# A change to a kernel

A Trainium2 kernel in raw Bass. Each change is traced through the code before it is run; then its result is given, and at the end why.

## The inputs

From the reference program:

~~~python
kernel_name = 'mk_seq_preln_d1_jaxref_r4_332231'
_drawn_inputs = setup_inputs
def setup_inputs(seed: int=0):
    np.random.seed(seed)
    _w = jnp.asarray
    def _L0_attn_setup():
        import jax, jax.numpy as jnp
        import numpy as np
        B, S, QD = (2, 1024, 512)
        H, D = (32, 64)
        INNER = H * D
        key = jax.random.key(seed)
        ks = jax.random.split(key, 6)
        scale = 1.0 / np.sqrt(QD)
        return {'hidden_states': jax.random.normal(ks[0], (B, S, QD), dtype=jnp.float32), 'Wq': jax.random.normal(ks[1], (QD, INNER), dtype=jnp.float32) * scale, 'Wk': jax.random.normal(ks[2], (QD, INNER), dtype=jnp.float32) * scale, 'Wv': jax.random.normal(ks[3], (QD, INNER), dtype=jnp.float32) * scale, 'Wo': jax.random.normal(ks[4], (INNER, QD), dtype=jnp.float32) * (1.0 / np.sqrt(INNER)), 'bo': jax.random.normal(ks[5], (QD,), dtype=jnp.float32) * 0.01}
    _L0_attn_in = _L0_attn_setup()
    def _L0_ffn_setup():
        import jax, jax.numpy as jnp
        import numpy as np
        E, TOP_K, D, H = (8, 2, 512, 352)
        B, S = (2, 512)
        key = jax.random.key(seed)
        ks = jax.random.split(key, 8)
        x = jax.random.normal(ks[0], (B, S, D), dtype=jnp.float32)
        gate_w = jax.random.normal(ks[1], (E, D), dtype=jnp.float32) * (1.0 / np.sqrt(D))
        gate_b = jax.random.normal(ks[2], (E,), dtype=jnp.float32) * 0.01
        bias = jnp.zeros((E,), dtype=jnp.float32)
        w1 = jax.random.normal(ks[3], (E, H, D), dtype=jnp.float32) * (1.0 / np.sqrt(D))
        b1 = jax.random.normal(ks[4], (E, H), dtype=jnp.float32) * 0.01
        w2 = jax.random.normal(ks[5], (E, D, H), dtype=jnp.float32) * (1.0 / np.sqrt(H))
        b2 = jax.random.normal(ks[6], (E, D), dtype=jnp.float32) * 0.01
        return {'x': x, 'gate_w': gate_w, 'gate_b': gate_b, 'bias': bias, 'w1': w1, 'b1': b1, 'w2': w2, 'b2': b2}
    _L0_ffn_in = _L0_ffn_setup()
    _d = {'L0_attn_hidden_states': _L0_attn_in['hidden_states'], 'L0_attn_Wq': _L0_attn_in['Wq'], 'L0_attn_Wk': _L0_attn_in['Wk'], 'L0_attn_Wv': _L0_attn_in['Wv'], 'L0_attn_Wo': _L0_attn_in['Wo'], 'L0_attn_bo': _L0_attn_in['bo'], 'L0_ffn_gate_w': _L0_ffn_in['gate_w'], 'L0_ffn_gate_b': _L0_ffn_in['gate_b'], 'L0_ffn_bias': _L0_ffn_in['bias'], 'L0_ffn_w1': _L0_ffn_in['w1'], 'L0_ffn_b1': _L0_ffn_in['b1'], 'L0_ffn_w2': _L0_ffn_in['w2'], 'L0_ffn_b2': _L0_ffn_in['b2']}
    _x0 = _d['L0_attn_hidden_states']
    _d['L0_attn_hidden_states'] = jax.random.normal(jax.random.fold_in(jax.random.key(seed), 1), (1, 2048, 512), dtype=_x0.dtype)
    del _x0
    return _d
def setup_inputs(seed=0):
    import zlib
    import numpy as np
    out = dict(_drawn_inputs(seed))
    spreads = {'L0_ffn_bias': (0.0, 0.1)}
    factors = {'L0_ffn_b1': 8.0, 'L0_ffn_b2': 8.0}
    for name, (base, spread) in spreads.items():
        noise = np.random.default_rng([zlib.crc32(name.encode()), seed]).standard_normal(out[name].shape)
        drawn = base * np.exp(spread * noise) if base else spread * noise
        out[name] = jnp.asarray(drawn.astype(out[name].dtype))
    for name, factor in factors.items():
        out[name] = (out[name] * factor).astype(out[name].dtype)
    return out
~~~

## The kernel

This version passes the check below. Parts that the changes do not touch are left out, as marked.

~~~python
from contextlib import ExitStack
import concourse.bass as bass
from concourse import mybir
F32 = mybir.dt.float32
F32R = mybir.dt.float32r
BF16 = mybir.dt.bfloat16
F16 = mybir.dt.float16
I32 = mybir.dt.int32
U32 = mybir.dt.uint32
ALU = mybir.AluOpType
ACT = mybir.ActivationFunctionType
AX_X = mybir.AxisListType.X
ds = bass.ds
P = 128
T = 2048
D = 512
INNER = 2048
HD = 64
NT = T // P
FB = D // P
CW = 512
NC = INNER // CW
# ... lines 23 to 25 left out
E = 8
H = 352
EH = E * H
HB = 3
HR = H - 2 * P
W1T = EH // P
# ... lines 32 to 34 left out
KB = 1024
BASE = 16512
def block_kernel(nc, x, Wq, Wk, Wv, Wo, bo, gate_w, gate_b, gbias, w1, b1, w2, b2, out):
    xnT_dram = nc.dram_tensor("xnT_dram", (NT, P, D), F32, kind="Internal").ap()
    xn2_dram = nc.dram_tensor("xn2_dram", (T + P, D), F32, kind="Internal").ap()
    def sb(name, cols, at, dt=F32, parts=P):
        assert at + (2 if dt in (BF16, F16) else 4) * cols <= 229344 - BASE, name
        return nc.alloc_sbuf_tensor_at(name, [parts, cols], dt, offset=BASE + at)
    wk_hi = sb("wk_hi", FB * INNER, 0, F32R)
    wk_lo = sb("wk_lo", FB * INNER, 32 * KB, F32R)
    xn = sb("xn", NT * D, 64 * KB)
# ... lines 46 to 53 left out
    kacc = sb("kacc", INNER, 160 * KB)
# ... lines 55 to 84 left out
    M0 = 200 * KB
    ident = sb("ident", P, M0)
    ones = sb("ones", P, M0 + 512, F32R)
    bd_hi = sb("bd_hi", P, M0 + 1024, F32R)
    bd_lo = sb("bd_lo", P, M0 + 2048, F32R)
    bo_b = sb("bo_b", D, M0 + 3072)
    scores = sb("scores", E, M0 + 5120)
    top8 = sb("top8", E, M0 + 5152)
    topi8 = sb("topi8", E, M0 + 5184, U32)
    gb_b = sb("gb_b", E, M0 + 5760)
    gb2_b = sb("gb2_b", E, M0 + 5792)
# ... lines 96 to 101 stand in the diff
    nrm = sb("nrm", 3 * HC, M0 + 5952)
    top = sb("top", NT * E, M0 + 6048)
    topi = sb("topi", NT * E, M0 + 6560, U32)
    slot_token = sb("slot_token", TW, M0 + 7072, I32)
    slot_gate = sb("slot_gate", TW, M0 + 7232)
    tile_expert = sb("tile_expert", TW, M0 + 7392, I32)
    b1T = sb("b1T", HB * E, M0 + 7552)
    gidx = sb("gidx", 2, M0 + 7648, I32)
    sidx = sb("sidx", 2, M0 + 7680, I32)
    b2T = sb("b2T", FB * E, M0 + 7712)
    zero = sb("zero", D, 198 * KB)
    w1_hi = sb("w1_hi", FB * EH, 0, F32R)
    w1_lo = sb("w1_lo", FB * EH, 44 * KB, F32R)
    w2_hi = sb("w2_hi", E * HB * D, 88 * KB, F32R)
    w2_lo = sb("w2_lo", E * HB * D, 136 * KB, F32R)
    w1_at = [(n * KB) for n in (152, 154, 156, 158, 190, 192, 194, *range(104, 122, 2), 134, 136, 182, 184, 186, 188)]
    w1_in = [sb(f"w1_in{k}", D, w1_at[k]) for k in range(W1T)]
    W2C = H + 1
    w2_at = [156 * KB, 156 * KB + 5664, 156 * KB + 2 * 5664, 156 * KB + 3 * 5664, 122 * KB, 122 * KB + 5664,
             184 * KB, 184 * KB + 5664]
    w2_in = [sb(f"w2_in{e}", FB * W2C, w2_at[e]) for e in range(E)]
# ... lines 123 to 125 left out
    RH = 4
    row_hot = sb("row_hot", RH * P, M0 + 1024, F32R)
    slot_of = sb("slot_of", NT * E, M0 + 3072)
    prod = sb("prod", 2 * NT * E, M0 + 3584)
    mask = sb("mask", (NT + 1) * E, M0 + 4608, BF16)
    R1 = 138 * KB
# ... lines 132 to 137 stand in the diff
    k128 = sb("k128", NT, R2 + 192)
    tri8 = sb("tri8", E * E, R2 + 256)
    pad = sb("pad", 1, R2 + 512)
    iota_r = sb("iota_r", P, R2 + 544, F16)
    idp = sb("idp", 2 * NT, R2 + 800, F16)
    before = sb("before", P, R2 + 864, BF16)
# ... lines 144 to 152 left out
    h_in = sb("h_in", H, 188 * KB)
    hT = sb("hT", HB * P, 188 * KB + 1408)
    hT_hi = sb("hT_hi", HB * P, 190 * KB + 896, F32R)
    hT_lo = sb("hT_lo", HB * P, 192 * KB + 384, F32R)
    xg = sb("xg", 2 * D, 196 * KB)
    y = sb("y", 2 * D, M0 + 1024)
    with ExitStack() as ctx:
        def pb(name, n=1):
            return ctx.enter_context(nc.psum_tensor(name, [P, n * 512], F32))
        def sem(name):
            return ctx.enter_context(nc.semaphore(name))
        pA = pb("pA", 4)
# ... lines 165 to 170 stand in the diff
        gw_put = sem("gw_put")
# ... lines 172 to 174 left out
        s_wq = [sem(f"s_wq{i}") for i in range(NC)]
# ... lines 176 to 179 left out
        consts_ready = sem("consts_ready")
        bT_put = sem("bT_put")
        bT_ready = sem("bT_ready")
# ... lines 183 to 227 left out
        o_put = sem("o_put")
# ... lines 229 to 235 left out
        score_ready = sem("score_ready")
        dump_stored = sem("dump_stored")
# ... lines 238 to 246 left out
        b2_put = sem("b2_put")
# ... lines 248 to 258 stand in the diff
        table_ready = sem("table_ready")
        slots_ready = sem("slots_ready")
# ... lines 261 to 274 left out
        y_put = sem("y_put")
# ... lines 276 to 283 stand in the diff
            w = min(P, W2C - (k - W1T) % HB * P)
            return bank[0:w], w, w2_to[0:w, (k - W1T) * D:(k - W1T + 1) * D]
        WQ_SPLIT = ((2, 1), (2, 3), (3, 1), (3, 2))
        def start_q(project, pair, kv, m, put_q, put_qsT, split_wq, times):
# ... lines 288 to 313 left out
            put_q(3)
# ... lines 315 to 320 stand in the diff
        m_bank = lambda n: pA[:, 0:512] if isinstance(n, int) and n >= NP - 4 else pX[:, :]
        halves = lambda a: a[:, :].rearrange("p (a n) -> p a n", a=2)
        @block.sync
        def _(sp):
            def load_wk(c):
                sp.dma_start(wk_in[:, :].rearrange("p (f n) -> p f n", f=FB),
# ... lines 327 to 335 stand in the diff
            sp.dma_start(gb_b[:, :], gate_b.partition_broadcast(P)).then_inc(s_small, 16)
            sp.dma_start(gb2_b[:, :], gbias.partition_broadcast(P)).then_inc(s_small, 16)
            for c in range(1, NC):
                sp.wait_ge(wk_hi_ready, c)
                sp.wait_ge(wk_lo_ready, c)
                load_wk(c)
            def load_wq(c):
                sp.dma_start(wk_in[:, :].rearrange("p (f n) -> p f n", f=FB),
                             Wq[:, c * CW:(c + 1) * CW].rearrange("(f p) n -> p f n", p=P)).then_inc(s_wq[c], 16)
            def load_pair(n, b):
                sp.dma_start(wv_in[:, b * D:(b + 1) * D].rearrange("p (f n) -> p f n", f=FB),
# ... lines 347 to 350 left out
            sp.wait_ge(wk_hi_ready, NC)
            sp.wait_ge(wk_lo_ready, NC)
# ... lines 353 to 376 left out
            sp.dma_start(out[T:T + P, :], zero[:, :]).then_inc(dump_stored, 16)
            sp.dma_start(xn2_dram[T:T + P, :], zero[:, :]).then_inc(dump_stored, 16)
# ... lines 379 to 384 left out
            sp.wait_ge(wq_lo_ready, 2 * NC)
# ... lines 386 to 388 left out
            def tile_io(t):
                sp.wait_ge(xnT_hi_ready, t + (NC * NT + 2))
                sp.wait_ge(xnT_lo_ready, t + (NC * NT + 2))
# ... lines 392 to 409 left out
            sp.wait_ge(q_put, NC * NT)
# ... lines 411 to 421 left out
            sp.wait_ge(w_put, 4)
# ... lines 423 to 426 left out
            sp.wait_ge(w_put, W1T)
# ... lines 428 to 431 left out
            sp.wait_ge(dump_stored, 32)
        @block.gpsimd
        def _(pool):
            pool.memset(ident[:, :], 1.0).then_inc(pool_own, 1)
            pool.wait_ge(pool_own, 1)
            pool.affine_select(ident[:, :], ident[:, :], pattern=[[-1, P]], base=0, channel_multiplier=1,
                               compare_op=ALU.is_equal, fill=0.0).then_inc(ident_ready, 1)
            pool.memset(eps[:, :], EPS).then_inc(consts_ready, 1)
            pool.memset(f(ones[:, :]), 1.0).then_inc(consts_ready, 1)
            pool.memset(f(bd_hi[:, :]), 0.0).then_inc(consts_ready, 1)
            pool.memset(f(bd_lo[:, :]), 0.0).then_inc(consts_ready, 1)
            pool.wait_ge(bT_ready, 1)
            pool.memset(kacc[:, :], 0.0).then_inc(consts_ready, 1)
            pool.wait_ge(consts_ready, 5)
            linked = [0]
            def link(ins):
                linked[0] += 1
                ins.then_inc(pool_link, 1)
                pool.wait_ge(pool_link, linked[0])
            def add_k(c, n, b):
                acc = kacc[:, ds(c * CW, CW)]
# ... lines 453 to 460 left out
                pool.tensor_tensor(acc, acc, f(k_lo[:, b * CW:(b + 1) * CW]), ALU.add).then_inc(kacc_done, 1)
            def keep_xn(t, b):
                pool.wait_ge(xn_ready, t + 1)
                pool.tensor_copy(xn[:, ds(t * D, D)], xn_new[:, b * D:(b + 1) * D]).then_inc(xn_kept, 1)
            for t in range(4):
                keep_xn(t, t % 2)
            for b in range(2):
                keep_xn(4 + b, b)
                add_k(0, b, b)
            with pool.Fori(1, NT // 2 - 2) as p:
                for b in range(2):
                    keep_xn(2 * p + (4 + b), b)
# ... lines 473 to 476 left out
            with pool.Fori(1, NC) as c:
# ... lines 478 to 500 left out
            pool.wait_ge(dump_stored, 32)
            link(pool.iota(iota_r32[:, :], pattern=[[1, P]], base=0, channel_multiplier=0))
            pool.tensor_copy(iota_r[:, :], iota_r32[:, :]).then_inc(r_consts, 1)
# ... lines 504 to 511 left out
            pool.wait_ge(qs_ready, NC * NT)
            pool.wait_ge(o_put, NC * NT)
# ... lines 514 to 527 stand in the diff
                pool.tensor_copy(gidx[:, b:b + 1], slot_token[:, ds(i, 1)]).then_inc(gidx_ready, 1)
                pool.wait_ge(gidx_ready, i + 1)
                pool.nop(nofuse=True)
                pool.indirect_dma_start(xg[:, b * D:(b + 1) * D], None, xn2_dram,
                                        bass.IndirectOffsetOnAxis(gidx[:, b:b + 1].bitcast(U32), 0)).then_inc(s_g[b], 16)
            def add_out(i, b, first=False):
                if not first:
# ... lines 535 to 537 left out
                pool.wait_ge(sidx_ready, i + 1)
# ... lines 539 to 546 stand in the diff
            with pool.Fori(1, NS // 2 - 1) as h:
                for b in range(2):
                    gather(2 * h + (b + 2), b)
                    add_out(2 * h + (b - 1), 1 - b)
            gather(NS - 1, 0)
# ... lines 552 to 554 left out
        def _(act):
            def split_wk(c):
                act.wait_ge(s_wk, 16 * c + 16)
                for b in range(FB):
                    i = nc.scalar.copy(wk_hi[:, (c * FB + b) * CW:(c * FB + b + 1) * CW],
                                       wk_in[:, b * CW:(b + 1) * CW])
                i.then_inc(wk_hi_ready, 1)
            def sqrt_var(t):
                act.wait_ge(var_ready, t + 1)
                nc.scalar.activation(rs[:, 0:1], mv[:, 1:2], ACT.Sqrt, bias=eps[:, :]).then_inc(sqrt_ready, 1)
            def put_xnT(t):
                act.wait_ge(xnT_put, t + 1)
                nc.scalar.copy(xnT[:, ds(t * D, D)], pT[:, :]).then_inc(xnT_ready, 1)
            def split_xnT(n, t, b):
                if isinstance(n, int) and n < 2:
                    act.wait_ge(xnT_ready, n + 1)
                else:
                    act.wait_ge(kproj_done, n - 1)
                    act.nop(nofuse=True)
                nc.scalar.copy(xnT_hi[:, b * D:(b + 1) * D], xnT[:, ds(t * D, D)]).then_inc(xnT_hi_ready, 1)
            def split_xn(n, t, b):
                if not (isinstance(n, int) and n < 2):
                    act.wait_ge(a_done, n - 1)
                nc.scalar.copy(xn_hi[:, b * D:(b + 1) * D], xn[:, ds(t * D, D)]).then_inc(xn_hi_ready, 1)
            def split_k(n, b):
# ... lines 580 to 583 left out
                nc.scalar.activation(k_hi[:, b * CW:(b + 1) * CW], pK[:, b * 512:(b + 1) * 512],
                                     ACT.Relu).then_inc(k_hi_ready, 1)
            def put_at(c):
                act.wait_ge(a_done, c * NT + NT)
                for b in range(2):
# ... lines 589 to 605 stand in the diff
                for b in range(2):
                    n = 2 * p + b
                    if not isinstance(p, int) or p < 6:
                        sqrt_var(n + 4)
                    if not isinstance(p, int) or p < 7:
                        put_xnT(n + 2)
                    split_k(n, b)
                    if not isinstance(p, int) or p < 7:
                        act.wait_ge(xnT_ready, n + 3)
                        split_xnT(n + 2, n + 2, b)
                        act.wait_ge(xn_kept, n + 2)
                    else:
                        split_xnT(n + 2, b, b)
# ... lines 619 to 628 left out
            def act_pair(n, j, b, jn=None):
# ... lines 630 to 633 left out
                nc.scalar.copy(ks_hl[:, 0:P], kacc[:, ds(n * P, P)]).then_inc(c_hi_ready, 1)
            def act_kv(n):
                act.wait_ge(kv_put, n + 1)
                nc.scalar.copy(part[:, :].rearrange("p (a n) -> p a n", a=2), halves(pT)[:, :, P:2 * P]).then_inc(part_ready, 1)
# ... lines 638 to 642 left out
            def act_m(n):
                act.wait_ge(m_put, n + 1)
                nc.scalar.copy(m_hi[:, ds(n * D, D)], m_bank(n)).then_inc(m_hi_ready, 1)
# ... lines 646 to 669 left out
            def half_wq(c, h):
                act.wait_ge(s_wq[c], 16)
                s = slice(h * 2 * CW, (h + 1) * 2 * CW)
                nc.scalar.copy(wq_hi[c][:, s], wk_in[:, s]).then_inc(wq_hi_ready, 1)
# ... lines 674 to 689 left out
            def act_qsT(m, b):
                act.wait_ge(qsT_put, m + 1)
                if not (isinstance(m, int) and m < 2):
                    act.wait_ge(o_put, m - 1)
                nc.scalar.copy(qsT_hi[:, b * CW:(b + 1) * CW], pA[:, (2 + b) * 512:(3 + b) * 512]).then_inc(qsT_hi_ready, 1)
            def act_qx(t, b):
                act.wait_ge(q_put, 4 * t - 4)
                act.wait_ge(s_xnTin, 16 * t - 16)
                nc.scalar.copy(xnT_hi[:, b * D:(b + 1) * D], xnT_in[:, :]).then_inc(xnT_hi_ready, 1)
# ... lines 699 to 707 left out
            def act_tile(t, b):
                for c in range(NC):
# ... lines 710 to 714 left out
                    if c == 2:
                        sqrt_var(NT + t - 1)
            act_tile(1, 1)
            act.wait_ge(s_gw, 32)
            for n in range(3):
                i = nc.scalar.copy(gw_bank[n], gw_late[:, n * D:(n + 1) * D])
# ... lines 721 to 724 left out
            act_tile(NT - 2, 0)
# ... lines 726 to 742 stand in the diff
                if not (isinstance(i, int) and i == 0):
                    act.wait_ge(h_put, i)
                nc.scalar.copy(gT_hi[:, :], pT[:, :]).then_inc(gT_hi_ready, 1)
            def act_h(i):
# ... lines 747 to 749 left out
                nc.scalar.copy(h_in[:, :], pK[:, 0:H]).then_inc(h_ready, 1)
            def act_silu(i, e):
# ... lines 752 to 754 left out
                for b in range(HB):
                    w = min(P, H - b * P)
# ... lines 757 to 765 left out
            act.wait_ge(slots_ready, 1)
            act.wait_ge(hT_ones, 1)
            act.wait_ge(w_put, WSTEPS)
# ... lines 769 to 774 left out
        def _(dve):
# ... lines 776 to 785 left out
            def stats(src, n):
                nc.vector.bn_stats(st6[:, :], src).then_inc(bn_stats_done, 1)
# ... lines 788 to 792 left out
            def layernorm1(t, b):
                stats(xn[:, ds(t * D, D)], t)
                newton_rstd(t)
                if not (isinstance(t, int) and t < 2):
                    dve.wait_ge(xnT_put, t - 1)
                    dve.wait_ge(xn_kept, t - 1)
                normalize(xn_new[:, b * D:(b + 1) * D], xn[:, ds(t * D, D)]).then_inc(xn_ready, 1)
            def lo(dst, src, hi):
                return nc.vector.tensor_tensor(dst, src, f(hi), ALU.subtract)
            def split_wk(c):
                dve.wait_ge(wk_hi_ready, c + 1)
                for b in range(FB):
                    s = slice((c * FB + b) * CW, (c * FB + b + 1) * CW)
                    i = lo(wk_lo[:, s], wk_in[:, b * CW:(b + 1) * CW], wk_hi[:, s])
                i.then_inc(wk_lo_ready, 1)
            def split_xnT(n, t, b):
                dve.wait_ge(xnT_hi_ready, n + 1)
                s = slice(b * D, (b + 1) * D)
                lo(xnT_lo[:, s], xnT[:, ds(t * D, D)], xnT_hi[:, s]).then_inc(xnT_lo_ready, 1)
            def split_xn(n, t, b):
                dve.wait_ge(xn_hi_ready, n + 1)
                s = slice(b * D, (b + 1) * D)
                lo(xn_lo[:, s], xn[:, ds(t * D, D)], xn_hi[:, s]).then_inc(xn_lo_ready, 1)
            def split_k(n, b):
                dve.wait_ge(k_hi_ready, n + 1)
                s = slice(b * CW, (b + 1) * CW)
                nc.vector.scalar_tensor_tensor(out=k_lo[:, s], in0=pK[:, b * 512:(b + 1) * 512], scalar=0.0,
                                               in1=f(k_hi[:, s]), op0=ALU.max, op1=ALU.subtract
                                               ).then_inc(k_lo_ready, 1)
            def put_at(c):
                dve.wait_ge(a_done, c * NT + NT)
# ... lines 824 to 836 stand in the diff
                    n = 2 * p + b
                    if not isinstance(p, int) or p < 6:
                        layernorm1(n + 4, b)
                    split_k(n, b)
                    split_xnT(n + 2, n + 2 if not isinstance(p, int) else (n + 2) % NT, b)
                    split_xn(n + 1, n + 1 if not isinstance(p, int) else (n + 1) % NT, 1 - b)
            dve.wait_ge(s_x[1], 64)
            chunk0_pair(0)
            split_wk(1)
            dve.wait_ge(s_x[2], 64)
            dve.wait_ge(s_x[3], 64)
# ... lines 848 to 854 left out
            def dve_pair(n, j, b):
# ... lines 856 to 860 left out
                lo(ks_hl[:, P:2 * P], kacc[:, ds(n * P, P)], ks_hl[:, 0:P]).then_inc(c_lo_ready, 1)
# ... lines 862 to 916 left out
            def dve_qsT(m, b):
                dve.wait_ge(qsT_hi_ready, m + 1)
                s = slice(b * CW, (b + 1) * CW)
                lo(qsT_lo[:, s], pA[:, (2 + b) * 512:(3 + b) * 512], qsT_hi[:, s]).then_inc(qsT_lo_ready, 1)
            def dve_qx(t, b):
                dve.wait_ge(xnT_hi_ready, t + (NC * NT + 1))
                s = slice(b * D, (b + 1) * D)
                lo(xnT_lo[:, s], xnT_in[:, :], xnT_hi[:, s]).then_inc(xnT_lo_ready, 1)
            def residual(t):
                dve.wait_ge(o_put, 4 * t + 4)
# ... lines 927 to 929 left out
                nc.vector.tensor_tensor(x2[:, :], pX[:, :], xb[:, :], ALU.add).then_inc(x2_ready, 1)
# ... lines 931 to 943 left out
            def put_scores(t):
                dve.wait_ge(dots_done, E * t + E)
                s = scores[:, :]
                nc.vector.tensor_tensor(s, s, gb_b[:, :], ALU.add).then_inc(score_sum, 1)
                dve.wait_ge(score_sum, t + 1)
                nc.vector.tensor_tensor(s, s, gb2_b[:, :], ALU.add).then_inc(score_ready, 1)
                dve.wait_ge(score_ready, t + 1)
                dve.nop(nofuse=True)
                nc.vector.max(top8[:, :], s).then_inc(top_done, 1)
                dve.wait_ge(top_done, t + 1)
                dve.nop(nofuse=True)
                nc.vector.max_index(topi8[:, :], top8[:, :], s).then_inc(topi_done, 1)
                nc.vector.tensor_copy(top[:, ds(t * E, E)], top8[:, :])
                dve.wait_ge(topi_done, t + 1)
                nc.vector.tensor_copy(topi[:, ds(t * E, E)], topi8[:, :]).then_inc(top_kept, 1)
# ... lines 959 to 964 left out
            def dve_tile(t, b, first=False):
                for c in range(NC):
                    m = 4 * t + c
                    if c == 2:
# ... lines 969 to 974 stand in the diff
                        dve_qx(t + 1, 1 - b)
                    if c == 2:
                        layernorm2(t - 1)
                    if first and c == 3:
                        dve.wait_ge(s_gw, 32)
                    if c == 3:
# ... lines 981 to 988 stand in the diff
                for b in range(2):
                    dve_tile(2 * h + b, b)
            dve_tile(NT - 2, 0)
# ... lines 992 to 1001 stand in the diff
            linked = [0]
            def link(ins):
                linked[0] += 1
# ... lines 1005 to 1016 stand in the diff
            top3, topi3 = by8(top[:, :]), by8(topi[:, :])
            dve.wait_ge(top_kept, NT)
            v.tensor_tensor(ch[:, 0:16], top3[:, :, 1], top3[:, :, 0], ALU.subtract).then_inc(gap_ready, 1)
            for c in range(2):
                i = v.tensor_copy(row(1)[:, c * NT:(c + 1) * NT], topi3[:, :, c])
            link(i)
            dve.wait_ge(r_consts, 1)
            link(v.tensor_tensor(by8(hot[:, :]), wide(row(1), E), many(iota_e[:, :], 2 * NT), ALU.is_equal))
# ... lines 1025 to 1027 left out
            link(v.tensor_scalar(ch[:, 0:16], ch[:, 16:32], 1.0, None, ALU.add))
            link(v.reciprocal(row(2)[:, 0:NT], ch[:, 0:16]))
# ... lines 1030 to 1037 stand in the diff
            link(v.tensor_tensor(c16, wide(n_e, NT), many(k128[:, :], E), ALU.is_gt))
# ... lines 1039 to 1041 left out
            link(v.tensor_tensor(small[:, 2 * E:3 * E], small[:, E:2 * E], small[:, 0:E], ALU.subtract))
# ... lines 1043 to 1048 left out
            link(v.tensor_reduce(row(3), by8(prod[:, :]), AX_X, ALU.add))
# ... lines 1050 to 1056 stand in the diff
            link(v.tensor_tensor(sv[:, :, 2, :], wide(row(5), TW), many(iota_j[:, :], 2 * NT), ALU.is_equal))
            v.tensor_tensor(sv[:, :, 0, :], th, wide(idp[:, :], TW), ALU.mult)
# ... lines 1059 to 1064 stand in the diff
                                ALU.is_equal).then_inc(row_hot_ready, 1)
# ... lines 1066 to 1079 stand in the diff
            v.memset(hT[96:97, 2 * P:3 * P], 1.0).then_inc(hT_ones, 1)
# ... lines 1081 to 1111 left out
        def _(pe):
            def three(dst, lhs, rhs, start, stop):
                nc.tensor.matmul(dst, lhs[0], rhs[0], start=start, stop=False)
                nc.tensor.matmul(dst, lhs[0], rhs[1], start=False, stop=False)
                return nc.tensor.matmul(dst, lhs[1], rhs[0], start=False, stop=stop)
            def two(pair, at, n):
# ... lines 1118 to 1128 stand in the diff
                    pe.wait_ge(xnT_ready, t)
                for i in range(FB):
                    last = nc.tensor.transpose(pT[:, i * P:(i + 1) * P], xn_new[:, b * D + i * P:b * D + (i + 1) * P], ident[:, :])
                last.then_inc(xnT_put, 1)
            def project_k(n, c, b):
# ... lines 1134 to 1136 left out
                for i in range(FB):
                    last = three(pK[:, b * 512:(b + 1) * 512], two((xnT_hi, xnT_lo), b * D + i * P, P),
                                 two((wk_hi, wk_lo), c * (FB * CW) + i * CW, CW), i == 0, i == FB - 1)
                last.then_inc(kproj_done, 1)
            def accumulate_at(n, b, start=False, stop=False):
                pe.wait_ge(xn_lo_ready, n + 1)
                pe.wait_ge(k_lo_ready, n + 1)
                for i in range(FB):
                    last = three(pA[:, i * 512:(i + 1) * 512], two((xn_hi, xn_lo), b * D + i * P, P),
                                 two((k_hi, k_lo), b * CW, CW), start, stop)
# ... lines 1147 to 1152 stand in the diff
                for b in range(2):
# ... lines 1154 to 1163 left out
            pe.wait_ge(wk_lo_ready, NC)
# ... lines 1165 to 1193 left out
            def project_q(m, t, c, b):
                if c == 0:
                    pe.wait_ge(xnT_lo_ready, t + (NC * NT + 1))
# ... lines 1197 to 1212 left out
            def times_m(m, c):
# ... lines 1214 to 1217 left out
                last.then_inc(o_put, 1)
# ... lines 1219 to 1235 left out
            times_m(4 * NT - 1, 3)
# ... lines 1237 to 1254 stand in the diff
                    if hb == 0:
                        pe.wait_ge(s_w2[e], 16)
# ... lines 1257 to 1266 stand in the diff
            nc.tensor.matmul(pT[:, 0:(NT + 1) * E], before[:, :], mask[:, :], start=True, stop=False)
            for t in range(NT):
                n = NT - t
                i = nc.tensor.matmul(pT[:, (t + 1) * E:(NT + 1) * E].rearrange("p (n e) -> p n e", e=E), ones_b[:, :],
# ... lines 1271 to 1285 stand in the diff
                if not (isinstance(i, int) and i == 0):
                    pe.wait_ge(gT_lo_ready, i)
                for n in range(FB):
                    last = nc.tensor.transpose(pT[:, n * P:(n + 1) * P], xg[:, b * D + n * P:b * D + (n + 1) * P], ident[:, :])
                last.then_inc(gT_put, 1)
            def pe_h(i, e):
# ... lines 1292 to 1294 left out
                for n in range(FB):
                    last = three(pK[:, 0:H], two((gT_hi, gT_lo), n * P, P), two((w1_hi, w1_lo), e * H + n * EH, H),
                                 n == 0, n == FB - 1)
                last.then_inc(h_put, 1)
            def pe_hT(i):
# ... lines 1300 to 1302 left out
                for n in range(HB):
                    w = min(P, H - n * P)
                    last = nc.tensor.transpose(pX[0:w, n * P:(n + 1) * P], h_in[:, n * P:n * P + w], ident[:, :])
                last.then_inc(hT_put, 1)
            def pe_y(i, e):
# ... lines 1308 to 1310 left out
                for n in range(HB):
                    w = min(P, W2C - n * P)
                    hs = (hT_hi[0:w, n * P:(n + 1) * P], hT_lo[0:w, n * P:(n + 1) * P])
                    at_ = e * (HB * D) + n * D
                    last = three(pK[:, 512:1024], hs, (w2_hi[0:w, ds(at_, D)], w2_lo[0:w, ds(at_, D)]),
                                 n == 0, n == HB - 1)
                last.then_inc(y_put, 1)
# ... lines 1318 to 1324 stand in the diff
            pe_hT(0)
# ... lines 1326 to 1358 left out
~~~

## The check

Each version is built for the chip and then run in the instruction-level simulator with its race detector on. The run must end, and the outputs must be finite and agree with the reference within bounds. A version can fail by a data race, a semaphore race, a deadlock, NaN or inf, wrong values, a read of memory that it has not written, or a refusal by the build. The simulator fills memory that was never written with NaN and refuses most reads of bytes that still belong to an earlier tile.

## Change 1, to the kernel above

~~~diff
--- before.py
+++ after.py
@@ -96,6 +96,7 @@
     b1_in = sb("b1_in", H, 164 * KB, parts=E)
     b2_in = sb("b2_in", P, 162 * KB, parts=FB * E)
     eps = sb("eps", 1, M0 + 5824)
+    warm = sb("warm", 1, M0 + 5632)
     st6 = sb("st6", 6, M0 + 5856)
     mv = sb("mv", 2, M0 + 5888)
     rs = sb("rs", 5, M0 + 5920)
@@ -132,6 +133,7 @@
     ch = sb("ch", 9 * 32, R1)
     ch_i = sb("ch_i", 3 * 32, R1 + 1152, I32)
     gate_hl = sb("gate_hl", 2 * 32, R1 + 1536, F32R)
+    w_raw = [sb(f"w_raw{i}", D, (142 + 2 * i) * KB if i < 4 else M0 + 1024 + 2048 * (i - 4)) for i in range(6)]
     R2 = 196 * KB
     iota_e = sb("iota_e", E, R2)
     iota_j = sb("iota_j", TW, R2 + 32)
@@ -165,6 +167,7 @@
         pK = pb("pK", 2)
         pT = pb("pT", 1)
         pX = pb("pX", 1)
+        s_first = sem("s_first")
         s_x = [sem(f"s_x{i}") for i in range(4)]
         s_b = sem("s_b")
         s_gw = sem("s_gw")
@@ -248,11 +251,15 @@
         w_put = sem("w_put")
         w_hi_ready = sem("w_hi_ready")
         w_lo_ready = sem("w_lo_ready")
+        w_raw_ready = sem("w_raw_ready")
+        w_pool_ready = sem("w_pool_ready")
+        row_hot2_ready = sem("row_hot2_ready")
         r_chain = sem("r_chain")
         gap_ready = sem("gap_ready")
         exp_ready = sem("exp_ready")
         mask_ready = sem("mask_ready")
         rank_put = sem("rank_put")
+        rows_ready = sem("rows_ready")
         vals_ready = sem("vals_ready")
         row_hot_ready = sem("row_hot_ready")
         row_hot_used = sem("row_hot_used")
@@ -276,8 +283,11 @@
         y_ready = sem("y_ready")
         w1_rows = w1.rearrange("e h d -> (e h) d")
         WSTEPS = W1T + E * HB
-        def w_step(k, w1_to, w2_to):
-            bank = pA[:, (k % 4) * 512:(k % 4 + 1) * 512]
+        w_bank = lambda k: (pA, pA, pK, pK)[k % 4][:, (2, 3, 0, 1)[k % 4] * 512:((2, 3, 0, 1)[k % 4] + 1) * 512]
+        POOL_STEPS = [k for k in range(WSTEPS) if k < 12 or k % 4 == 1]
+        DVE_STEPS = [k for k in range(WSTEPS) if k not in POOL_STEPS]
+        raw = lambda k: w_raw[POOL_STEPS.index(k) % 4] if k < W1T else w_raw[4 + POOL_STEPS.index(k) % 2]
+        def w_step(k, w1_to, w2_to, bank):
             if k < W1T:
                 return bank.rearrange("p (f n) -> p f n", f=FB), P, \
                     w1_to[:, :].rearrange("p (f n) -> p f n", f=FB)[:, :, k * P:(k + 1) * P]
@@ -315,6 +325,7 @@
             m(n + 3)
         block = ctx.enter_context(nc.Block())
         f = lambda a: a.bitcast(F32)
+        row = lambda n: ch[:, n * 32:(n + 1) * 32]
         blocks = lambda a: a[:, :].rearrange("p (f n) -> p f n", f=FB)
         hl = lambda a: a[:, :].rearrange("p (f n) -> p f n", f=FB)
         gw_bank = (pA[:, 0:512], pA[:, 512:1024], pT[:, :])
@@ -327,9 +338,10 @@
                              Wk[:, c * CW:(c + 1) * CW].rearrange("(f p) n -> p f n", p=P)).then_inc(s_wk, 16)
             for g in range(4):
                 for t in range(4 * g, 4 * g + 4):
-                    sp.dma_start(xn[:, t * D:(t + 1) * D], x[t * P:(t + 1) * P, :]).then_inc(s_x[g], 16)
+                    sp.dma_start(xn[:, t * D:(t + 1) * D], x[t * P:(t + 1) * P, :]).then_inc(s_x[g] if t else s_first, 16)
+                    if t == 0:
+                        load_wk(0)
                 if g == 0:
-                    load_wk(0)
                     sp.dma_start(b1_in[:, :], b1).then_inc(s_b, 16)
                     sp.dma_start(b2_in[:, :], b2.rearrange("e (f n) -> (e f) n", n=P)).then_inc(s_b, 16)
             sp.dma_start(bo_b[:, :], bo.partition_broadcast(P)).then_inc(s_small, 16)
@@ -514,14 +526,6 @@
             pool.wait_ge(x2_stored, 16 * NT)
             pool.wait_ge(xn2_stored, 16 * NT)
             pool.wait_ge(dots_done, E * NT)
-            pool.wait_ge(w_put, 4)
-            for e in range(E):
-                if e == 6:
-                    pool.wait_ge(w_put, W1T)
-                pool.tensor_copy(w2_in[e][:, :].rearrange("p (f n) -> p f n", f=FB)[:, :, H:H + 1],
-                                 b2T[:, e * FB:(e + 1) * FB].unsqueeze(2)).then_inc(b2_put, 1)
-            pool.wait_ge(slots_ready, 1)
-            pool.wait_ge(dump_stored, 32)
             def gather(i, b, first=False):
                 if not first:
                     pool.wait_ge(gT_put, i - 1)
@@ -539,8 +543,33 @@
                 pool.nop(nofuse=True)
                 pool.indirect_dma_start(out, bass.IndirectOffsetOnAxis(sidx[:, b:b + 1].bitcast(U32), 0),
                                         y[:, b * D:(b + 1) * D], None, compute_op=ALU.add).then_inc(s_add, 16)
-            gather(0, 0, True)
-            gather(1, 1, True)
+            def put_b2(e):
+                pool.tensor_copy(w2_in[e][:, :].rearrange("p (f n) -> p f n", f=FB)[:, :, H:H + 1],
+                                 b2T[:, e * FB:(e + 1) * FB].unsqueeze(2)).then_inc(b2_put, 1)
+            def pool_lo(k):
+                pool.wait_ge(w_raw_ready, POOL_STEPS.index(k) + 1)
+                src, rows, dst = w_step(k, w1_lo, w2_lo, raw(k))
+                hi = w_step(k, w1_hi, w2_hi, raw(k))[2]
+                pool.tensor_tensor(dst, src, f(hi), ALU.subtract).then_inc(w_pool_ready, 1)
+            for k in POOL_STEPS[:8]:
+                pool_lo(k)
+            for e in range(6):
+                put_b2(e)
+            pool.wait_ge(rows_ready, 1)
+            for a in range(3, 2 * NT, 4):
+                if a >= RH:
+                    pool.wait_ge(row_hot_used, a - RH + 1)
+                pool.tensor_scalar(row_hot[:, a % RH * P:(a % RH + 1) * P], iota_r[:, :], row(4)[:, a:a + 1], None,
+                                   ALU.is_equal).then_inc(row_hot2_ready, 1)
+            for k in POOL_STEPS[8:]:
+                if k >= W1T and k - 4 < W1T:
+                    pool.wait_ge(w_put, W1T)
+                    put_b2(6)
+                    put_b2(7)
+                    pool.wait_ge(slots_ready, 1)
+                    gather(0, 0, True)
+                    gather(1, 1, True)
+                pool_lo(k)
             gather(2, 0)
             gather(3, 1)
             add_out(0, 0, True)
@@ -589,17 +618,18 @@
                     i = nc.scalar.copy(at[:, b * CW:(b + 1) * CW], pA[:, b * 512:(b + 1) * 512])
                 i.then_inc(at_act, 1)
             act.wait_ge(consts_ready, 1)
+            nc.scalar.activation(warm[:, :], eps[:, :], ACT.Sqrt)
+            sqrt_var(0)
+            sqrt_var(1)
+            split_wk(0)
+            for t in range(2):
+                put_xnT(t)
+                split_xnT(t, t, t)
+                sqrt_var(t + 2)
             act.wait_ge(bT_put, 1)
             nc.scalar.copy(b1T[:, 0:2 * E], pX[:, 32:32 + 2 * E])
             nc.scalar.copy(b1T[0:HR, 2 * E:3 * E], pX[0:HR, 32 + 2 * E:32 + 3 * E])
             nc.scalar.copy(b2T[:, :], pX[:, 64:96]).then_inc(bT_ready, 1)
-            sqrt_var(0)
-            split_wk(0)
-            for t in range(1, 4):
-                sqrt_var(t)
-                if t >= 2:
-                    put_xnT(t - 2)
-                    split_xnT(t - 2, t - 2, t - 2)
             act.wait_ge(xn_kept, 1)
             split_xn(0, 0, 0)
             def chunk0_pair(p):
@@ -726,17 +756,27 @@
             act_tile(NT - 1, 1)
             act_qsT(4 * NT - 1, 1)
             sqrt_var(2 * NT - 1)
+            def w_hi(k):
+                act.wait_ge(w_put, k + 1)
+                src, rows, dst = w_step(k, w1_hi, w2_hi, w_bank(k))
+                nc.scalar.copy(dst, src).then_inc(w_hi_ready, 1)
+                if k in POOL_STEPS:
+                    p = POOL_STEPS.index(k)
+                    if p >= 4:
+                        act.wait_ge(w_pool_ready, p - 3 if k < W1T else p - 1)
+                    src, rows, _ = w_step(k, w1_hi, w2_hi, w_bank(k))
+                    copy = raw(k)[:, :].rearrange("p (f n) -> p f n", f=FB) if k < W1T else raw(k)[0:rows]
+                    nc.scalar.copy(copy, src).then_inc(w_raw_ready, 1)
+            act.wait_ge(o_put, NC * NT)
+            for k in range(6):
+                w_hi(k)
             act.wait_ge(gap_ready, 1)
             nc.scalar.activation(ch[:, 16:32], ch[:, 0:16], ACT.Exp).then_inc(exp_ready, 1)
-            def w_hi(k):
-                act.wait_ge(w_put, k + 1)
-                src, rows, dst = w_step(k, w1_hi, w2_hi)
-                nc.scalar.copy(dst, src).then_inc(w_hi_ready, 1)
-            for k in range(7):
+            for k in range(6, 16):
                 w_hi(k)
             act.wait_ge(row_hot_used, 32)
             nc.scalar.copy(table[:, :], pX[:, 0:3 * TW]).then_inc(table_ready, 1)
-            for k in range(7, WSTEPS):
+            for k in range(16, WSTEPS):
                 w_hi(k)
             def act_gT(i):
                 act.wait_ge(gT_put, i + 1)
@@ -824,13 +864,14 @@
                 for b in range(2, 4):
                     i = nc.vector.tensor_copy(at[:, b * CW:(b + 1) * CW], pA[:, b * 512:(b + 1) * 512])
                 i.then_inc(at_dve, 1)
-            dve.wait_ge(s_x[0], 64)
+            dve.wait_ge(s_first, 16)
             layernorm1(0, 0)
+            dve.wait_ge(s_x[0], 48)
+            layernorm1(1, 1)
             split_wk(0)
-            for t in range(1, 4):
-                layernorm1(t, t % 2)
-                if t >= 2:
-                    split_xnT(t - 2, t - 2, t - 2)
+            for t in range(2):
+                split_xnT(t, t, t)
+                layernorm1(t + 2, t)
             split_xn(0, 0, 0)
             def chunk0_pair(p):
                 for b in range(2):
@@ -969,6 +1010,8 @@
                         residual(t - 1)
                         dve.wait_ge(x2_ready, t)
                         stats(x2[:, :], t + (NT - 1))
+                        if not first:
+                            put_scores(t - 2)
                     dve_qsT(m - 1, (c - 1) % 2)
                     dve_q(m, c)
                     if c == 0 and not (isinstance(t, int) and t == NT - 1):
@@ -981,8 +1024,6 @@
                         dots(t - 1, 0, 4)
                     if c == 0 and not first:
                         dots(t - 2, 4, E)
-                    if c == 1 and not first:
-                        put_scores(t - 2)
             dve_tile(1, 1, True)
             dve.wait_ge(gw_put, 1)
             with dve.Fori(1, NT // 2 - 1) as h:
@@ -992,10 +1033,10 @@
             dve_tile(NT - 1, 1)
             dve_qsT(4 * NT - 1, 1)
             dots(NT - 2, 4, E)
-            put_scores(NT - 2)
             residual(NT - 1)
             dve.wait_ge(x2_ready, NT)
             stats(x2[:, :], 2 * NT - 1)
+            put_scores(NT - 2)
             layernorm2(NT - 1)
             dots(NT - 1, 0, E)
             put_scores(NT - 1)
@@ -1005,12 +1046,15 @@
                 ins.then_inc(r_chain, 1)
                 dve.wait_ge(r_chain, linked[0])
             def w_lo(k):
+                if k in POOL_STEPS:
+                    return
+                if k == W1T:
+                    dve.wait_ge(w_pool_ready, len([n for n in POOL_STEPS if n < W1T]))
                 dve.wait_ge(w_hi_ready, k + 1)
-                src, rows, dst = w_step(k, w1_lo, w2_lo)
-                hi = w_step(k, w1_hi, w2_hi)[2]
+                src, rows, dst = w_step(k, w1_lo, w2_lo, w_bank(k))
+                hi = w_step(k, w1_hi, w2_hi, w_bank(k))[2]
                 nc.vector.tensor_tensor(dst, src, f(hi), ALU.subtract).then_inc(w_lo_ready, 1)
             v = nc.vector
-            row = lambda n: ch[:, n * 32:(n + 1) * 32]
             wide = lambda a, n: a.unsqueeze(2).to_broadcast([P, a.shape[1], n])
             many = lambda a, n: a.unsqueeze(1).to_broadcast([P, n, a.shape[1]])
             by8 = lambda a: a.rearrange("p (n e) -> p n e", e=E)
@@ -1030,8 +1074,6 @@
             link(v.tensor_tensor(row(2)[:, NT:2 * NT], ch[:, 16:32], row(2)[:, 0:NT], ALU.mult))
             link(v.tensor_copy(gate_hl[:, 0:32], row(2)))
             link(lo(gate_hl[:, 32:64], row(2), gate_hl[:, 0:32]))
-            for k in range(4):
-                w_lo(k)
             dve.wait_ge(rank_put, 1)
             n_e = pT[:, NT * E:(NT + 1) * E]
             c16 = cmp[:, 0:E * NT].rearrange("p (e k) -> p e k", e=E)
@@ -1050,7 +1092,7 @@
             link(v.tensor_copy(ch_i[:, 0:32], row(3)))
             v.tensor_scalar(ch_i[:, 32:64], ch_i[:, 0:32], P - 1, None, ALU.bitwise_and)
             link(v.tensor_scalar(ch_i[:, 64:96], ch_i[:, 0:32], 7, None, ALU.logical_shift_right))
-            v.tensor_copy(row(4), ch_i[:, 32:64])
+            v.tensor_copy(row(4), ch_i[:, 32:64]).then_inc(rows_ready, 1)
             link(v.tensor_copy(row(5), ch_i[:, 64:96]))
             sv = slot_val[:, :].rearrange("p (a v j) -> p a v j", v=3, j=TW)
             th = f(slot_val[:, :]).rearrange("p (a v j) -> p a v j", v=3, j=TW)[:, :, 2, :]
@@ -1059,6 +1101,8 @@
             link(v.tensor_tensor(sv[:, :, 1, :], th, wide(f(gate_hl[:, 0:32]), TW), ALU.mult))
             v.tensor_tensor(sv[:, :, 2, :], th, wide(f(gate_hl[:, 32:64]), TW), ALU.mult).then_inc(vals_ready, 1)
             for a in range(2 * NT):
+                if a % 4 == 3:
+                    continue
                 if a >= RH:
                     dve.wait_ge(row_hot_used, a - RH + 1)
                 v.tensor_scalar(row_hot[:, a % RH * P:(a % RH + 1) * P], iota_r[:, :], row(4)[:, a:a + 1], None,
@@ -1066,14 +1110,14 @@
             link(v.tensor_tensor(by8(cmp[:, :]), many(small[:, E:2 * E], TW), wide(iota_j[:, :], E), ALU.is_le))
             link(v.tensor_reduce(padt[:, 0:TW], by8(cmp[:, :]), AX_X, ALU.add))
             link(v.tensor_scalar(tile_expert[:, :], padt[:, 0:TW], float(E - 1), None, ALU.min))
-            for k in range(4, 7):
+            for k in range(12, 16):
                 w_lo(k)
             dve.wait_ge(table_ready, 1)
             link(v.tensor_scalar(padt[:, 0:TW], table[:, 0:TW], 0.0, pad[:, :], ALU.is_equal, ALU.mult))
             v.tensor_tensor(slot_gate[:, :], table[:, TW:2 * TW], table[:, 2 * TW:3 * TW], ALU.add)
             v.scalar_tensor_tensor(out=slot_token[:, :], in0=table[:, 0:TW], scalar=-1.0, in1=padt[:, 0:TW],
                                    op0=ALU.add, op1=ALU.add).then_inc(slots_ready, 1)
-            for k in range(7, WSTEPS):
+            for k in range(16, WSTEPS):
                 w_lo(k)
             dve.wait_ge(w_put, WSTEPS)
             link(v.memset(hT[96:128, 2 * P:3 * P], 0.0))
@@ -1118,11 +1162,6 @@
                 return (pair[0][:, at:at + n] if isinstance(at, int) else pair[0][:, ds(at, n)],
                         pair[1][:, at:at + n] if isinstance(at, int) else pair[1][:, ds(at, n)])
             pe.wait_ge(ident_ready, 1)
-            pe.wait_ge(s_b, 32)
-            for b in range(HB):
-                w = min(P, H - b * P)
-                nc.tensor.transpose(pX[0:w, 32 + b * E:32 + (b + 1) * E], b1_in[:, b * P:b * P + w], ident[0:E, 0:E])
-            nc.tensor.transpose(pX[:, 64:96], b2_in[:, :], ident[0:32, 0:32]).then_inc(bT_put, 1)
             def transpose_xn(t, b):
                 pe.wait_ge(xn_ready, t + 1)
                 if not (isinstance(t, int) and t == 0):
@@ -1147,6 +1186,11 @@
                 last.then_inc(a_done, 1)
             for t in range(2):
                 transpose_xn(t, t)
+            pe.wait_ge(s_b, 32)
+            for b in range(HB):
+                w = min(P, H - b * P)
+                nc.tensor.transpose(pX[0:w, 32 + b * E:32 + (b + 1) * E], b1_in[:, b * P:b * P + w], ident[0:E, 0:E])
+            nc.tensor.transpose(pX[:, 64:96], b2_in[:, :], ident[0:32, 0:32]).then_inc(bT_put, 1)
             pe.wait_ge(wk_lo_ready, 1)
             project_k(0, 0, 0)
             def chunk0_pair(p):
@@ -1237,18 +1281,19 @@
             def w_transpose(k):
                 if k == 0:
                     pe.wait_ge(s_w1a, 16 * 7)
-                    pe.wait_ge(score_ready, NT)
                     pe.wait_ge(qsT_lo_ready, NC * NT)
                 if k == 7:
                     pe.wait_ge(s_w1b, 16 * 9)
                 if k == 16:
                     pe.wait_ge(s_w1c, 16 * 6)
-                if k >= 4:
-                    pe.wait_ge(w_lo_ready, k - 3)
-                bank = (k % 4) * 512
+                if k - 4 in POOL_STEPS:
+                    pe.wait_ge(w_raw_ready, POOL_STEPS.index(k - 4) + 1)
+                elif k - 4 in DVE_STEPS:
+                    pe.wait_ge(w_lo_ready, DVE_STEPS.index(k - 4) + 1)
+                bank = w_bank(k)
                 if k < W1T:
                     for b in range(FB):
-                        i = nc.tensor.transpose(pA[:, bank + b * P:bank + (b + 1) * P],
+                        i = nc.tensor.transpose(bank[:, b * P:(b + 1) * P],
                                                 w1_in[k][:, b * P:(b + 1) * P], ident[:, :])
                 else:
                     e, hb = divmod(k - W1T, HB)
@@ -1257,10 +1302,10 @@
                         pe.wait_ge(b2_put, e + 1)
                     w = min(P, W2C - hb * P)
                     for b in range(FB):
-                        i = nc.tensor.transpose(pA[0:w, bank + b * P:bank + (b + 1) * P],
+                        i = nc.tensor.transpose(bank[0:w, b * P:(b + 1) * P],
                                                 w2_in[e][:, b * W2C + hb * P:b * W2C + hb * P + w], ident[:, :])
                 i.then_inc(w_put, 1)
-            for k in range(4):
+            for k in range(8):
                 w_transpose(k)
             pe.wait_ge(mask_ready, 1)
             pe.wait_ge(r_consts, 1)
@@ -1271,15 +1316,15 @@
                                      mask[:, t * E:(t + 1) * E].unsqueeze(1).to_broadcast([P, n, E]),
                                      start=False, stop=t == NT - 1)
             i.then_inc(rank_put, 1)
-            for k in range(4, 7):
+            for k in range(8, 16):
                 w_transpose(k)
             pe.wait_ge(vals_ready, 1)
             for a in range(2 * NT):
-                pe.wait_ge(row_hot_ready, a + 1)
+                pe.wait_ge(row_hot2_ready if a % 4 == 3 else row_hot_ready, a // 4 + 1 if a % 4 == 3 else a - a // 4 + 1)
                 nc.tensor.matmul(pX[:, 0:3 * TW], row_hot[:, a % RH * P:(a % RH + 1) * P],
                                  slot_val[:, a * 3 * TW:(a + 1) * 3 * TW], start=a == 0,
                                  stop=a == 2 * NT - 1).then_inc(row_hot_used, 1)
-            for k in range(7, WSTEPS):
+            for k in range(16, WSTEPS):
                 w_transpose(k)
             def pe_gT(i, b):
                 pe.wait_ge(s_g[b], 16 * (i // 2) + 16 if isinstance(i, int) else 8 * i + (16 - 8 * b))
@@ -1318,7 +1363,8 @@
             def expert(i):
                 return pe.value_load(tile_expert[0:1, ds(i, 1)], min_val=0, max_val=E - 1)
             pe.wait_ge(slots_ready, 1)
-            pe.wait_ge(w_lo_ready, WSTEPS)
+            pe.wait_ge(w_lo_ready, len(DVE_STEPS))
+            pe.wait_ge(w_pool_ready, len(POOL_STEPS))
             pe_gT(0, 0)
             pe_h(0, expert(0))
             pe_gT(1, 1)
~~~

### Trace

1. Hunks in the diff's order:
- `warm`, 4 bytes at M0+5632.
- `w_raw` 0..5: four at 142..148 KB, two at M0+1024 and M0+3072.
- New semaphores `s_first`, `w_raw_ready`, `w_pool_ready`, `row_hot2_ready`, `rows_ready`.
- `w_step` takes a bank; `w_bank` rotates pA banks 2, 3 and pK banks 0, 1; steps are divided into `POOL_STEPS` and `DVE_STEPS`.
- `row` moves up.
- SP: x tile 0 goes to `s_first`, and `load_wk(0)` follows it.
- Pool: `put_b2`, `pool_lo`, a quarter of the `row_hot` blocks, gathers 0 and 1 inside the loop.
- ACT: a warm Sqrt; `sqrt_var`, `split_wk(0)`, `put_xnT`, `split_xnT` now come before the `bT_put` wait and `bT_ready`; `w_hi` adds raw copies.
- DVE: new opening order; `put_scores` moves; `w_lo` skips Pool steps; `rows_ready`.
- PE: bias transposes move behind `transpose_xn(0..1)`; `w_transpose` waits and banks change; the final waits are divided.

2. x loads. Tile 0 adds 16 to `s_first`; tiles 1..3 add 48 to `s_x[0]`. DVE waits `s_first` 16, then `s_x[0]` 48. Every x byte of group 0 is covered before its bn_stats, and 48 is the full total, so no partial DMA count can satisfy it.

3. Warm Sqrt. It reads `eps` after `consts_ready` 1, whose first increment is the eps memset. It writes `warm`, which no printed line reads. Printed neighbours are `topi8`, ending at M0+5216, and `gb_b`, starting at M0+5760. Some allocations are left out, so nothing is concluded beyond this.

4. Opening of PE. `transpose_xn(0)` needs `xn_ready` 1, and `transpose_xn(1)` needs `xn_ready` 2 and the ACT copy `xnT_ready` 1. Then `pe.wait_ge(s_b, 32)` and the bias transposes into pX give `bT_put` 1. DVE makes `xn_ready` 1 and 2 in `layernorm1(0, 0)` and `layernorm1(1, 1)`; both have t < 2 and skip the `xnT_put` and `xn_kept` waits. ACT supplies `sqrt_var(0)` and `sqrt_var(1)` first. After `split_wk(0)` it runs `put_xnT(0)`. PE thus reaches `bT_put` 1.

5. Opening of ACT, in order: warm, sqrt 0, sqrt 1, `split_wk(0)`; trip t=0: `put_xnT(0)`, `split_xnT(0)`, `sqrt_var(2)`; trip t=1: `put_xnT(1)`, `split_xnT(1)`, `sqrt_var(3)`; only then `act.wait_ge(bT_put, 1)` and the copies ending in `.then_inc(bT_ready, 1)`. `sqrt_var(3)` begins with `act.wait_ge(var_ready, t + 1)`, so it needs `var_ready` 4.

6. Opening of DVE, in order: layernorm 0, layernorm 1, `split_wk(0)`, `split_xnT(0)`, `layernorm1(2, 0)`, `split_xnT(1)`, `layernorm1(3, 1)`. The statistics of tile 2 come before its waits, so `var_ready` reaches 3 and `sqrt_var(2)` passes. Then `layernorm1(2, 0)` executes `dve.wait_ge(xnT_put, t - 1)` = 1, which is met, and `dve.wait_ge(xn_kept, t - 1)` = 1. Who supplies `xn_kept` 1?

7. `xn_kept` is incremented in Pool's `keep_xn`. Pool's order is: memsets, affine_select, four `consts_ready` increments, `pool.wait_ge(bT_ready, 1)`, `pool.memset(kacc[:, :], 0.0)`, `pool.wait_ge(consts_ready, 5)`, then `for t in range(4): keep_xn(t, t % 2)`. The diff leaves this prefix alone. So `keep_xn(0, 0)` cannot run before `bT_ready` 1. The kacc wait is needed because kacc (160..168 KB) covers `b1_in` and `b2_in`.

8. Does this close into a cycle?
- ACT stands at `sqrt_var(3)`, wanting `var_ready` 4.
- The fourth statistics are in `layernorm1(3, 1)`, behind DVE's `xn_kept` 1 wait in `layernorm1(2, 0)`.
- `xn_kept` 1 needs Pool past `bT_ready` 1.
- `bT_ready` is raised by ACT after `sqrt_var(3)`.

Each engine follows its own instruction stream, so none can skip its wait. Could an omitted line of `stats` bring `var_ready` to 4 early? `stats(src, n)` runs once per layernorm and `sqrt_var(t)` awaits t + 1, so only three calls have happened. The old order raised `bT_ready` ahead of every `sqrt_var`, with PE's bias transposes first as well, so that chain was open. The new order closes it on every schedule.

9. PE in that state: after `bT_put` it waits `wk_lo_ready` 1, which is met, and may go into `project_k(0, 0, 0)`. It supplies neither `bT_ready` nor `xn_kept`, so it gives no way out.

10. The tail, briefly. Pool steps are 0..11 plus k % 4 == 1 from 13, and DVE takes the others. For k < W1T = 22 the raw slot reuse waits `w_pool_ready` p-3, matching four slots. In the w2 part there are two slots and the wait is p-1, which matches too. `row_hot`: a % 4 == 3 gives eight Pool blocks and 24 DVE blocks, with PE counts a//4 + 1 and a - a//4 + 1; at a=31 the Pool count is 8. `w_transpose` waits for the consumer of step k-4: a raw copy for Pool steps, `w_lo_ready` for DVE steps, and the raw copy comes after the hi copy on ACT. Pool reads only SBUF (`raw`), never PSUM, as the Trainium skill's PSUM page demands of GpSimd.

11. One build question: `w_step` calls `bank.rearrange` on `raw(k)`, a bare tensor rather than a slice. Whether that resolves is not decided by printed code; it stays a small chance of an earlier refusal.

12. Weighing: the certain fault is the four-link cycle ACT `var_ready` 4, DVE `xn_kept` 1, Pool `bT_ready` 1, back to ACT, met in the opening before any output. No earlier race was found. The forecast is a deadlock.

Verdict before the run: it deadlocks (chance of passing: 3 in 100).

### Result

The version deadlocked.

~~~text
DeadlockException: Deadlock detected!
simulate(): machine quiescent with 17 timeline(s) still parked — deadlock:
  core 0 I-2164: parked on SemWait { wait: SyncWait { sync_type: semaphore, id: 133, ant_name: Some("xn_kept"), wait_mode: sem_ge_imm, wait_value: Some(1), wait_reg: None }, receive_overhead_ns: 7 }
  core 0 I-226: parked on SemWait { wait: SyncWait { sync_type: semaphore, id: 140, ant_name: Some("wk_hi_ready"), wait_mode: sem_ge_imm, wait_value: Some(2), wait_reg: None }, receive_overhead_ns: 0 }
  core 0 I-3892: parked on SemWait { wait: SyncWait { sync_type: semaphore, id: 132, ant_name: Some("xn_ready"), wait_mode: sem_ge_imm, wait_value: Some(3), wait_reg: None }, receive_overhead_ns: 12 }
  core 0 I-427: parked on SemWait { wait: SyncWait { sync_type: semaphore, id: 122, ant_name: Some("bT_ready"), wait_mode: sem_ge_imm, wait_value: Some(1), wait_reg: None }, receive_overhead_ns: 35 }
  core 0 I-879: parked on SemWait { wait: SyncWait { sync_type: semaphore, id: 130, ant_name: Some("var_ready"), wait_mode: sem_ge_imm, wait_value: Some(4), wait_reg: None }, receive_overhead_ns: 8 }
[cut]
~~~

## Trying a fix

Step 8 found this cycle: `xn_kept` 1 is DVE's wait, `bT_ready` 1 Pool's, `var_ready` 4 ACT's. The message is cut. A repair must raise `bT_ready` before `sqrt_var(3)`; moving only that call keeps the bias copies late.

~~~diff
--- before.py
+++ after.py
@@ -626,9 +626,11 @@
                 put_xnT(t)
                 split_xnT(t, t, t)
-                sqrt_var(t + 2)
+                if t == 0:
+                    sqrt_var(2)
             act.wait_ge(bT_put, 1)
             nc.scalar.copy(b1T[:, 0:2 * E], pX[:, 32:32 + 2 * E])
             nc.scalar.copy(b1T[0:HR, 2 * E:3 * E], pX[0:HR, 32 + 2 * E:32 + 3 * E])
             nc.scalar.copy(b2T[:, :], pX[:, 64:96]).then_inc(bT_ready, 1)
+            sqrt_var(3)
             act.wait_ge(xn_kept, 1)
             split_xn(0, 0, 0)
~~~

After `put_xnT(1)` and `split_xnT(1, 1, 1)` ACT needs only `bT_put` 1, which PE raises after `transpose_xn(1, 1)`. `bT_ready` then frees Pool, `keep_xn(0, 0)` frees DVE, and the fourth `var_ready` frees `sqrt_var(3)`. No count changes. The remaining risk is a second fault in the tail, where `w_transpose` no longer waits for `score_ready` and some buffers stand in left-out lines. A pass is more likely than not. Chance of passing: 76 in 100.

The patched version passed the check.

The pass confirms that raising `bT_ready` ahead of `sqrt_var(3)` opens the cycle; the patched version was not run on a chip. It cures the fault and gives up a little of the change: the bias copies again precede one `sqrt_var`. "A repair must raise `bT_ready` before `sqrt_var(3)`" is too strong: `keep_xn(0, 0)` needs only `xn_ready` 1, so moving it ahead of Pool's `bT_ready` wait would also open the cycle.

## Why change 1 failed

The deciding rule, that each engine meets its waits in its own program order, rests on the Trainium skill's page on the architecture's big picture, which gives each engine its own instruction stream and program counter; the order of the waits comes from the code. Before the change ACT raised `bT_ready` ahead of `sqrt_var(0)`, and PE's bias transposes came ahead of `transpose_xn`, so Pool's wait depended on no layernorm. The Trainium skill's page on debugging hangs names unsatisfiable semaphore waits as a cause of hangs, so a chip would hang too (not run).

The trace in hindsight. Steps 5 to 8 decided it and hold. One count is wrong: step 12 calls the cycle four-link, while it has three waits on three engines. Step 9 is borne out in its conclusion: PE is a bystander, parked further on than the step followed it, at `xn_ready` 3. The doubt in step 11 about `rearrange` on `raw(k)` is settled, since the version was built and reached simulation. Step 3 left the space around `warm` open and step 10 was brief; the patched version keeps those lines, and its run raised no fault there.

To carry over. When work on one engine is moved ahead of a semaphore increment, follow every engine waiting for that increment and check that none of the moved work's own waits depends on what those engines do afterwards.
